# A change to a kernel

A Trainium2 kernel in raw Bass. Each change is traced through the code before it is run; then its result is given, and at the end why.

## The inputs

The reference program's inputs, by name, type and shape:

~~~text
x: float32 [1, 2048, 256]
ctx_1024: float32 [1, 1601, 256]
mask_Bx1xS2_bf1: bool [1, 1, 1601]
L0_attn_Wq: float32 [256, 256]
L0_attn_bq: float32 [256]
L0_attn_Wk: float32 [256, 256]
L0_attn_bk: float32 [256]
L0_attn_Wv: float32 [256, 256]
L0_attn_bv: float32 [256]
L0_attn_Wo: float32 [256, 256]
L0_attn_bo: float32 [256]
L0_attn_gamma: float32 [256]
L0_attn_beta: float32 [256]
L0_attn_W1: float32 [256, 1024]
L0_attn_b1: float32 [1024]
L0_attn_W2: float32 [1024, 256]
L0_attn_b2: float32 [256]
L0_xattn_Wq: float32 [256, 256]
L0_xattn_bq: float32 [256]
L0_xattn_Wk: float32 [256, 256]
L0_xattn_bk: float32 [256]
L0_xattn_Wv: float32 [256, 256]
L0_xattn_bv: float32 [256]
L0_xattn_Wo: float32 [256, 256]
L0_xattn_bo: float32 [256]
L0_ffn_wi: float32 [1024, 256]
L0_ffn_bi: float32 [1024]
L0_ffn_wo: float32 [256, 1024]
L0_ffn_bo: float32 [256]
L0_ffn_lora_A: float32 [8, 16, 256]
L0_ffn_lora_B: float32 [8, 1024, 16]
L0_ffn_gate_w: float32 [8, 256]
L0_ffn_gate_b: float32 [8]
L1_attn_qkv_w: float32 [768, 256]
L1_attn_qkv_b: float32 [768]
L1_attn_fc_w: float32 [256, 256]
L1_attn_fc_b: float32 [256]
L1_xattn_Wq: float32 [256, 256]
L1_xattn_bq: float32 [256]
L1_xattn_Wk: float32 [256, 256]
L1_xattn_bk: float32 [256]
L1_xattn_Wv: float32 [256, 256]
L1_xattn_bv: float32 [256]
L1_xattn_Wo: float32 [256, 256]
L1_xattn_bo: float32 [256]
L1_ffn_gate_w: float32 [256, 8]
L1_ffn_gate_b: float32 [8]
L1_ffn_w1: float32 [8, 256, 1024]
L1_ffn_b1: float32 [8, 1024]
L1_ffn_w2: float32 [8, 1024, 256]
L1_ffn_b2: float32 [8, 256]
~~~

## The kernel

This version passes the check below. Parts that the changes do not touch are left out, as marked.

~~~python
import concourse.bass as bass
from concourse import mybir
from contextlib import ExitStack
from functools import partial
F32 = mybir.dt.float32
BF16 = mybir.dt.bfloat16
U8 = mybir.dt.uint8
U32 = mybir.dt.uint32
I32 = mybir.dt.int32
ALU = mybir.AluOpType
ACT = mybir.ActivationFunctionType
AX = mybir.AxisListType
P = 128
S = 2048
D = 256
DT = D // P
NT = S // P
# ... lines 18 to 20 left out
SH = 16
COLUMNS = 32
NSH = D // SH
GH = 4
NG = NSH // GH
QC = 512
NQ = S // QC
QT = QC // P
DFF = 1024
FT = DFF // P
E = 8
R = 16
EXPERT_TILES = 2 * NT + E - 1
NEG = -1.0e30
# ... lines 35 to 39 left out
BAND = 64
BAND_PARTS = ((0, P, 0), (P, 3 * P, 0), (3 * P, QC, P))
class Attention:
    def __init__(self, kind, keys, head_dim):
        self.kind, self.keys, self.head_dim = kind, keys, head_dim
        self.tiles = keys // P + (1 if kind == "band" else 0)
        self.halves = head_dim // SH
        self.heads = GH // self.halves
        self.units = self.heads // 2
        self.pairs = [len(self.key_tiles(c)) for c in range(NQ)]
        self.pairs_group = sum(self.pairs)
        self.jobs = [self.heads * QT * len(self.max_chunks(QT * c)) for c in range(NQ)]
        self.jobs_group = sum(self.jobs)
    def key_tiles(self, c):
        if self.kind == "band":
            return list(range(QT // 2))
        if self.kind == "causal":
            return list(range(min(self.tiles, QT * (c + 1))))
        return list(range(self.tiles))
    def first_query(self, c, kt):
        return max(kt - QT * c, 0) * P if self.kind == "causal" else 0
    def key_start(self, i):
        if self.kind == "band":
            return min(max(i * P - BAND, 0), self.keys - P)
        return i * P
    def max_chunks(self, t):
        if self.kind == "band":
            lo, hi = max(t * P - BAND, 0), min((t + 1) * P + BAND, S)
            return [(lo, hi - lo)]
        end = min(self.keys, (t + 1) * P) if self.kind == "causal" else self.keys
        return [(k, min(QC, end - k)) for k in range(0, end, QC)]
def clear_semaphores(nc, held):
    nc.clear_and_free_semaphores(held)
    held.clear()
    nc.all_engine_barrier()
def constants(sb):
    c = {"semaphores": []}
    c["ident"] = sb("ident", [P, P], F32)
# ... lines 78 to 86 stand in the diff
    with ExitStack() as ctx:
        user = ctx.enter_context(nc.sbuf_tensor("user_mask", [1, CTX], U8))
        rows = ctx.enter_context(nc.sbuf_tensor("mask_rows", [1, 3, S], BF16))
        ones = ctx.enter_context(nc.sbuf_tensor("ones_bf", [P, P], BF16))
        done, s_x, s_user, s_rows, s_store, s_ones, s_ones_set, s_zeros = (
            ctx.enter_context(nc.semaphore(n)) for n in ("const_done", "load_x", "load_mask", "mask_rows",
                                                         "store_masks", "ones", "ones_set", "zeros"))
        block = ctx.enter_context(nc.Block())
        @block.sync
        def _(sp):
            sp.dma_start(user[:, :], t["mask"]).then_inc(s_user, 16)
# ... lines 98 to 108 left out
        def _(dve):
# ... lines 110 to 113 left out
            dve.memset(rows[:, 1, CTX:S], NEG).then_inc(s_rows, 1)
            dve.memset(rows[:, 2, CTX:S], NEG).then_inc(s_rows, 1)
            dve.wait_ge(s_user, 16)
            dve.tensor_scalar(rows[:, 2, 0:CTX], user[:, :], 1.0, -NEG, ALU.subtract,
                              ALU.mult).then_inc(s_rows, 1)
        @block.gpsimd
        def _(pool):
            n = 0
            def fill(dst, value):
                nonlocal n
                pool.memset(dst, value).then_inc(done, 1)
                n += 1
                pool.wait_ge(done, n)
            def select(dst, op, fill_value, base, pattern, mult):
                nonlocal n
                pool.affine_select(out=dst, in_=dst, compare_op=op, fill=fill_value, base=base, pattern=pattern,
                                   channel_multiplier=mult).then_inc(done, 1)
                n += 1
                pool.wait_ge(done, n)
            fill(v_grp[:, :, :, :], 1.0)
            for eye in (c["ident"], c["ident_bf"]):
# ... lines 135 to 155 stand in the diff
class RowNorm:
    def __init__(self, nc, name, sb, pb, sem, x_tok, x_fm, cst, gain=None):
        self.x_tok, self.x_fm, self.cst, self.gain = x_tok, x_fm, cst, gain
        self.stat = sb("rn_stat", [P, NT, 6], F32)
        self.mean_var = sb("rn_mean_var", [P, NT, 2], F32)
        self.std = sb("rn_std", [P, NT], F32)
        self.inv = sb("rn_inv", [P, NT], F32)
        self.ps = [pb(f"rn_ps{i}", [P, QC], F32) for i in range(2)] if x_fm is not None else None
        self.s_stat, self.s_mv, self.s_std, self.s_inv, self.s_x, self.s_turn, self.s_fm = map(
            sem, ("rn_stat", "rn_mv", "rn_std", "rn_inv", "rn_x", "rn_turn", "rn_fm"))
        self.per_tile = 3 if gain is not None else 1
# ... lines 167 to 170 left out
    def root(self, act, quad):
        q = slice(quad * 4, quad * 4 + 4)
# ... lines 173 to 175 left out
    def scale(self, dve, quad):
        q = slice(quad * 4, quad * 4 + 4)
# ... lines 178 to 202 left out
def load_stacks(sp, at, g, slot, q_st, k_st, parts_q, parts_k, s_load):
    for n, (qp, kp) in enumerate(zip(Q_PARTS, K_PARTS)):
        rows = slice(n, ROWS_SPLIT, len(Q_PARTS))
        for st, parts, part, length in ((q_st, parts_q, qp, S), (k_st, parts_k, kp, at.keys)):
            src = parts[part, bass.ds(g * GH * SH, GH * SH), 0:length]
            sp.dma_start(st[rows, bass.ds(slot, 1), :, 0:length],
                         src.rearrange("(o j d) n -> d o j n", d=SH, o=1)).then_inc(s_load, 16)
LOADS = 2 * len(Q_PARTS)
class GroupAhead:
    def __init__(self, nc, at, name, maxima, stacks, parts, s_load, mask, cst):
        self.at, self.maxima, self.stacks, self.parts, self.s_load, self.mask = at, maxima, stacks, parts, s_load, mask
        self.window = MaxStream.windows(at)[0]
        self.count = len(self.window.entries)
        self.turn_at = {x: c for (_, c), x in self.window.turn_at.items()}
        self.s_mask = nc.alloc_semaphore(f"{name}_mask")
        cst["semaphores"].append(self.s_mask)
    def start(self, sp):
        for slot in range(2):
            for j in range(GH):
                sp.dma_start(self.stacks[1][ROW_MASK:ROW_MASK + 1, slot, j, 0:self.at.keys],
# ... lines 223 to 226 left out
    def send(self, sp, x, s_read):
        self.maxima.send(sp, self.maxima.s_early, 0, self.turn_at[x], s_read, x + 1)
    def finish(self, sp):
        sp.wait_ge(self.s_mask, 16 * 2 * GH)
    def product(self, pe, x, bank, s_product):
# ... lines 232 to 234 left out
        self.maxima.product(pe, 0, self.window.entries[x], bank, s_product)
    def reduce(self, dve, x, bank, s_read, count):
        self.maxima.reduce(dve, 0, self.window.entries[x], bank, s_read, count)
class StepAhead:
    def __init__(self, nc, name, plan, maxima, q_st, cst):
        self.plan, self.maxima, self.q_st = plan, maxima, q_st
        self.count = plan.ahead
        self.turn_at = {x: s for s, x in plan.turn_entry.items() if x < plan.ahead}
        self.s_ones = nc.alloc_semaphore(f"{name}_ones")
# ... lines 244 to 247 left out
    def load(self, sp, part):
        self.maxima.load(sp, part)
    def send(self, sp, x, s_read):
        self.maxima.send(sp, self.turn_at[x], s_read, x + 1)
    def finish(self, sp):
        sp.wait_ge(self.s_ones, 16)
    def product(self, pe, x, bank, s_product):
        self.maxima.product(pe, x, bank, s_product)
    def reduce(self, dve, x, bank, s_read, count):
        self.maxima.reduce(dve, x, bank, s_read, count)
def project(nc, at, name, x_fm, kv_fm, kv_source, w, bias, v_bias, value_rows, parts_q, parts_k, ahead, cst,
# ... lines 259 to 261 left out
    first = len(units) // DT
# ... lines 263 to 269 left out
    with ExitStack() as ctx:
        def sb(n, shape, dt):
            return ctx.enter_context(nc.sbuf_tensor(f"{name}_{n}", shape, dt))
        def sem(n):
            cst["semaphores"].append(nc.alloc_semaphore(f"{name}_{n}"))
            return cst["semaphores"][-1]
# ... lines 276 to 287 left out
        s_vmm, s_vout, s_clear = sem("vmm"), sem("vout"), sem("clear")
        s_store = [sem(f"store{i}") for i in range(NS)]
        s_wk, s_wv, s_kv, s_pad = sem("wk"), sem("wv"), sem("kv"), sem("pad")
        block = ctx.enter_context(nc.Block())
        @block.sync
        def _(sp):
# ... lines 294 to 301 left out
            for u, (side, m, k, n) in enumerate(units):
                for x in ahead.turn_at:
                    if x in entries_after(u):
                        ahead.send(sp, x, s_read)
# ... lines 306 to 317 left out
            for x in ahead.turn_at:
                if x >= entries_after(len(units) - 1).stop:
                    ahead.send(sp, x, s_read)
# ... lines 321 to 324 left out
        def _(pe):
            def entries(some):
                for x in some:
# ... lines 328 to 342 left out
            for u, (side, m, k, n) in enumerate(units):
                if u == S // QC:
                    pe.wait_ge(s_wk, 16)
                    if kv_source is not None:
                        pe.wait_ge(s_kv, 16)
                        pe.wait_ge(s_pad, 1)
# ... lines 349 to 374 left out
        def _(pool):
            if kv_source is not None:
                pool.memset(kv_fm[:, :, CTX:CTXP], 0.0).then_inc(s_pad, 1)
                pool.wait_ge(s_pad, 1)
            if clear_values is not None:
                pool.memset(clear_values, 1.0).then_inc(s_clear, 1)
# ... lines 381 to 386 left out
        def _(dve):
# ... lines 388 to 394 left out
            def entries(some):
                for x in some:
                    dve.wait_ge(s_product, x + 1)
                    ahead.reduce(dve, x, ps_m[x % 2], s_read, x + 1)
            def v_tiles():
                if clear_values is not None:
                    dve.wait_ge(s_clear, 1)
# ... lines 402 to 421 left out
class MaxStream:
    AHEAD = {"full": 84, "causal": 64, "band": 14}
    @staticmethod
    def sequence(at, groups):
        out, waiting = [], []
        for dg in range(groups):
            for c in range(NQ):
                jobs = [(h, a, i, k, n) for h in range(at.heads) for a in range(QT)
                        for i, (k, n) in enumerate(at.max_chunks(QT * c + a))]
                for job in jobs:
                    out.append(("max", dg, c) + job + (job is jobs[-1],))
# ... lines 433 to 435 left out
                waiting.append((("turn", dg, c), 4))
        return out + [w for w, _ in waiting]
    @classmethod
    def windows(cls, at):
        one, two = cls.sequence(at, 1), cls.sequence(at, 2)
        ahead = cls.AHEAD[at.kind]
        return cls(one[:ahead]), cls(two[ahead:ahead + len(one)]), cls(one[ahead:])
    def __init__(self, entries):
        self.entries = entries
        self.turn_at = {e[1:3]: x for x, e in enumerate(entries) if e[0] == "turn"}
    def spread(self, at):
        starts = {(0, c): sum(at.pairs[:c]) for c in range(NQ)}
        starts[(1, 0)] = at.pairs_group
        due = [(max(starts[step] - 1.5, 1), x + 1) for step, x in self.turn_at.items() if step in starts]
# ... lines 450 to 459 left out
        self.places, done = [], 0
        for k in range(at.pairs_group):
# ... lines 462 to 466 left out
            self.places.append(row)
class BankRing:
    def __init__(self, at, body, end, turn_at, banks):
        self.banks = banks
        self.order = []
        for g in range(NG):
            stream, k = body if g < NG - 1 else end, 0
            for c in range(NQ):
                for i in range(at.pairs[c]):
                    self.order += [("max", g, x) for place in stream.places[k] for x in place]
                    if i == turn_at and g * NQ + c > 0:
# ... lines 478 to 489 left out
class Maxima:
    def __init__(self, nc, at, name, sb, stacks, cst):
        self.at, self.cst = at, cst
        self.q_st, self.k_st = stacks
        self.columns = at.heads * QT
# ... lines 495 to 497 left out
        self.early = len(MaxStream.windows(at)[0].turn_at)
        self.s_found = nc.alloc_semaphore(f"{name}_neg")
        self.s_early = nc.alloc_semaphore(f"{name}_early")
        self.s_sent = nc.alloc_semaphore(f"{name}_negd")
        cst["semaphores"] += [self.s_found, self.s_early, self.s_sent]
    def sent(self, engine, n):
        if type(n) is int and n < self.early:
            engine.wait_ge(self.s_early, 16 * self.at.heads * (n + 1))
        else:
            engine.wait_ge(self.s_sent, 16 * self.at.heads * (n + 1 - self.early))
    def product(self, pe, g, entry, bank, s_product):
        at, q_st, k_st, cst = self.at, self.q_st, self.k_st, self.cst
        dg, c = entry[1:3]
        if entry[0] == "turn":
            pe.wait_ge(self.s_found, (g + dg) * NQ + c + 1)
            pe.transpose(bank[:, :].bitcast(BF16)[0:self.columns, 0:P], self.neg[:, :],
                         cst["ident_bf"][:, :]).then_inc(s_product, 1)
            return
        h, a, i, k, w, last = entry[3:]
        t, slot = QT * c + a, (g + dg) % 2
        out = bank[:, 0:w]
        masked = at.kind == "band" or (at.kind == "causal" and k + w == (t + 1) * P)
        for half in range(at.halves):
            rows = ROW_MASK + 1 if half == 0 else ROWS_SPLIT
            j = at.halves * h + half
            for q in range(0, P, COLUMNS):
                start = t * P + q
                mm = pe.matmul(out[q:q + COLUMNS, :], q_st[0:rows, slot, j, start:start + COLUMNS],
                               k_st[0:rows, slot, j, k:k + w], start=(half == 0),
                               stop=(half == at.halves - 1 and not masked), skip_group_check=True)
        if masked:
            if at.kind == "band":
                m, edge = cst["band_q"][:, k - t * P + BAND:k - t * P + BAND + w], out
            else:
                m, edge = cst["causal_q"][:, :], bank[:, w - P:w]
            for q in range(0, P, COLUMNS):
                mm = pe.matmul(edge[q:q + COLUMNS, :], cst["ident_bf"][:, q:q + COLUMNS], m, start=False, stop=True,
                               skip_group_check=True)
        mm.then_inc(s_product, 1)
    def reduce(self, dve, g, entry, bank, s_read, count):
        dg, c = entry[1:3]
        n = (g + dg) * NQ + c
# ... lines 540 to 544 left out
        h, a, i, k, w, last = entry[3:]
        dve.tensor_reduce(self.part[:, h * QT + a, i:i + 1], bank[:, 0:w], AX.X, ALU.max).then_inc(s_read, 1)
        if last:
# ... lines 548 to 551 left out
    def send(self, queue, s_sent, slot, c, s_read, count):
        queue.wait_ge(s_read, count)
        for h in range(self.at.heads):
            queue.dma_start(self.q_st[ROW_MAX:ROW_MAX + 1, bass.ds(slot, 1), self.at.halves * h,
                                   c * QC:(c + 1) * QC],
                         self.row[h * QT:(h + 1) * QT, :]).then_inc(s_sent, 16)
def attend(nc, at, name, v_tok, parts_q, parts_k, o_tok, stacks, maxima, s_load, closing, cst, behind):
    scale = float(at.head_dim) ** -0.5
    HEADS, UNITS, HALVES = at.heads, at.units, at.halves
# ... lines 561 to 563 left out
    V_FIRST = 6 if at.kind == "band" else 2
    TURN_AT = 1 if at.kind == "band" else 2
    body.spread(at)
    end.spread(at)
    with ExitStack() as ctx:
        def sb(n, shape, dt):
            return ctx.enter_context(nc.sbuf_tensor(f"{name}_{n}", shape, dt))
        def pb(n, shape, dt):
            return ctx.enter_context(nc.psum_tensor(f"{name}_{n}", shape, dt))
        def sem(n):
            cst["semaphores"].append(nc.alloc_semaphore(f"{name}_{n}"))
            return cst["semaphores"][-1]
        inv_den = sb("inv_den", [P, QT, GH, 1], F32)
        o_raw = sb("o_raw", [P, QC], F32)
        prob = sb("prob", [P, 2, HEADS, QC], F32)
        ps_s = [pb(f"ps_s{i}", [P, 2, QC], F32) for i in range(2)]
# ... lines 580 to 585 stand in the diff
        s_msc = sem("msc")
        s_mred = sem("mred")
        s_ocopy = sem("ocopy")
        s_turn = sem("turn")
        s_inv = sem("inv")
        s_norm = sem("norm")
        block = ctx.enter_context(nc.Block())
        def pairs_before(g, c):
            return g * at.pairs_group + sum(at.pairs[:c])
        def entries_before(g):
            return g * total
        def slot(g):
            return g % 2
        @block.sync
        def _(sp):
            load_closing(sp, *closing)
            with sp.Fori(0, NG - 1) as g:
                sp.wait_ge(s_load, 16 * LOADS * (g + 1))
                sp.wait_ge(s_pv, 2 + pairs_before(g, 0))
                load_stacks(sp, at, g + 1, slot(g + 1), q_st, k_st, parts_q, parts_k, s_load)
            sp.wait_ge(s_pv, 2 + pairs_before(NG, 0))
            behind(sp)
        @block.gpsimd
        def _(pool):
            pool.sem_inc(s_prob, 2)
            pool.sem_inc(s_pv, 2)
            pool.sem_inc(s_ocopy, 1)
            pool.sem_inc(s_turn, 1)
            def group(g, stream):
                pool.wait_ge(s_pv, 2 + pairs_before(g, 0))
                for some in (slice(0, V_FIRST), slice(V_FIRST, at.tiles)):
# ... lines 617 to 624 stand in the diff
        def _(pe):
            def scores(g, c, k, kt, u, un, between):
                bank = ps_s[k % 2 if UNITS == 1 else u]
                pe.wait_ge(s_prob, un + 1)
                for hh in range(2):
# ... lines 630 to 639 stand in the diff
                                rows = ROW_MAX + 1 if half == 0 else ROWS_SPLIT
                                j = HALVES * h + half
                                for q in range(0, P, COLUMNS):
# ... lines 643 to 649 stand in the diff
                            key = kt * P + q
                            mm = pe.matmul(bank[q:q + COLUMNS, hh, q0:QC],
# ... lines 652 to 661 stand in the diff
            def times_v(g, c, i, k, kt):
                if i == 0:
                    pe.wait_ge(s_ocopy, g * NQ + c + 1)
                    if c == 0:
                        pe.wait_ge(s_vgrp, 2 * g + 1)
# ... lines 667 to 672 stand in the diff
                    for part, (lo, hi, q0) in enumerate(BAND_PARTS):
                        a = 2 * kt * P + q0
                        for j in range(GH):
                            mm = pe.matmul(ps_o[32 * j:32 * j + 32, a:a + hi - lo], v_grp[:, t + part, j, :],
                                           prob[:, k % 2, j // HALVES, lo:hi], start=(i == 0 and part == 0),
                                           stop=(i == n - 1), skip_group_check=True)
                else:
                    q0 = at.first_query(c, kt)
                    for j in range(GH):
                        mm = pe.matmul(ps_o[32 * j:32 * j + 32, q0:QC], v_grp[:, kt, j, :],
                                       prob[:, k % 2, j, q0:QC],
                                       start=(i == 0), stop=(i == n - 1), skip_group_check=True)
                mm.then_inc(s_pv, 1)
            def bank_free(step):
# ... lines 687 to 691 left out
                else:
                    pe.wait_ge(s_mred, entries_before(user[1]) + user[2] + 1)
# ... lines 694 to 701 left out
            def group(g, stream, before):
                k = 0
                for c in range(NQ):
                    n = g * NQ + c
                    maxima.sent(pe, n)
                    for i, kt in enumerate(at.key_tiles(c)):
                        places = [partial(entries, g, stream, place) for place in stream.places[k]]
                        for u in range(UNITS):
                            scores(g, c, k, kt, u, UNITS * (pairs_before(g, 0) + k) + u, places[u])
                        if UNITS == 1:
                            places[1]()
                        places[2]()
                        if before is not None:
                            times_v(*before)
                        places[3]()
                        if i == TURN_AT and n > 0:
                            turn_out(n - 1)
                        before = (g, c, i, k, kt)
                        k += 1
                return before
            def entries(g, stream, place):
                for x in place:
                    stream_entry(g, stream, x)
            def stream_entry(g, stream, x):
                ahead = [i for i, e in enumerate(stream.entries) if e[1] == 1]
# ... lines 727 to 730 left out
                maxima.product(pe, g, stream.entries[x], ring.bank(step), s_msc)
# ... lines 732 to 737 left out
        def _(act):
            def copy_o(g, c):
                n = g * NQ + c
                act.wait_ge(s_pv, 2 + pairs_before(g, c + 1))
                act.wait_ge(s_turn, n + 1)
                act.activation(o_raw[:, :], ps_o[:, :], ACT.Copy).then_inc(s_ocopy, 1)
            def group(g, first=False):
                k = 0
                for c in range(NQ):
                    for i in range(at.pairs[c]):
                        pair = pairs_before(g, 0) + k
                        act.wait_ge(s_pv, pair + (2 if k == 0 and at.pairs_group % 2 else 1))
                        for u in range(UNITS):
                            un = UNITS * pair + u
                            act.wait_ge(s_scores, un + 1)
                            bank = ps_s[k % 2 if UNITS == 1 else u]
                            q0 = at.first_query(c, at.key_tiles(c)[i])
                            act.activation(prob[:, k % 2, 2 * u:2 * u + 2, q0:QC], bank[:, :, q0:QC], ACT.Exp,
                                           scale=scale).then_inc(s_prob, 1)
# ... lines 757 to 759 left out
            act.wait_ge(s_prob, 2)
# ... lines 761 to 767 left out
        def _(dve):
            def normalise(g, c, like):
# ... lines 770 to 772 left out
                heads = bank[:, :].rearrange("p (a j d) -> p a j d", a=QT, j=GH)
# ... lines 774 to 776 left out
                dve.reciprocal(inv_den[:, :, :, :], heads[:, :, :, SH:SH + 1]).then_inc(s_inv, 1)
                dve.wait_ge(s_inv, n + 1)
                dve.tensor_tensor(o_tok[:, cc * QT:(cc + 1) * QT, bass.ds(gg * GH * SH, GH * SH)]
                                  .rearrange("p a (j d) -> p a j d", d=SH), heads[:, :, :, 0:SH],
                                  inv_den[:, :, :, :].to_broadcast((P, QT, GH, SH)), ALU.mult).then_inc(s_norm, 1)
            def group(g, stream, like):
                k = 0
                for c in range(NQ):
                    for i in range(at.pairs[c]):
                        for place in stream.places[k]:
                            for x in place:
                                count = entries_before(g) + x + 1
                                dve.wait_ge(s_msc, count)
                                maxima.reduce(dve, g, stream.entries[x], ring.bank(("max", like, x)), s_mred, count)
# ... lines 791 to 808 left out
def close_attention(nc, name, x_tok, dst, x_fm, o_tok, closing, keep, cst):
    with ExitStack() as ctx:
        def sb(n, shape, dt):
            return ctx.enter_context(nc.sbuf_tensor(f"{name}_{n}", shape, dt))
        def pb(n, shape, dt):
            return ctx.enter_context(nc.psum_tensor(f"{name}_{n}", shape, dt))
        def sem(n):
            cst["semaphores"].append(nc.alloc_semaphore(f"{name}_{n}"))
            return cst["semaphores"][-1]
# ... lines 818 to 821 left out
        s_turn, s_fm, s_mm, s_base, s_y = map(sem, ("turn", "fm", "mm", "base", "y"))
        norm = RowNorm(nc, name, sb, pb, sem, dst, x_fm, cst, gain)
        LAG = 7
        block = ctx.enter_context(nc.Block())
# ... lines 826 to 895 left out
        self.at, self.name, self.keep, self.mask = at, name, keep, mask
        self.parts_q, self.parts_k, self.values = parts_q, parts_k, values
class Plan:
    LEAD = 5
    TURN_AT = 2
    def __init__(self, segments):
        self.segments = segments
        self.steps = [(si, c, g) for si in range(len(segments)) for c in range(NQ) for g in range(NG)]
        self.pairs, self.first = [], []
        for s, (si, c, g) in enumerate(self.steps):
            self.first.append(len(self.pairs))
            self.pairs += [(s, i, kt) for i, kt in enumerate(segments[si].at.key_tiles(c))]
# ... lines 908 to 916 left out
    def place_entries(self):
        placed, waiting = [], []
        for s, (si, c, g) in enumerate(self.steps):
# ... lines 920 to 923 left out
            weight, all_weight = 0, sum(j[4] + 60 for j in jobs)
# ... lines 925 to 935 left out
        self.places = [[[] for _ in range(4)] for _ in range(self.total)]
# ... lines 937 to 990 left out
class StepMaxima:
    def __init__(self, nc, plan, name, sb, q_st, k_st, masks, cst):
        self.plan, self.cst, self.masks = plan, cst, masks
# ... lines 994 to 999 left out
        self.s_sent = nc.alloc_semaphore(f"{name}_negd")
        self.s_load = [nc.alloc_semaphore(f"{name}_load{i}") for i in range(3)]
        cst["semaphores"] += [self.s_found, self.s_sent] + self.s_load
# ... lines 1003 to 1007 left out
    def load(self, sp, s):
        si, c, g = self.plan.steps[s]
        seg = self.plan.segments[si]
        heads = slice(g * GH * SH, (g + 1) * GH * SH)
# ... lines 1012 to 1026 left out
    def product(self, pe, x, bank, s_product):
        entry = self.plan.entries[x]
        if entry[0] == "turn":
            pe.wait_ge(self.s_found, entry[1] + 1)
            pe.transpose(bank[:, :].bitcast(BF16)[0:GH * QT, 0:P], self.neg[:, :],
                         self.cst["ident_bf"][:, :]).then_inc(s_product, 1)
            return
        s, h, a, i, k, w, last = entry[1:]
# ... lines 1035 to 1040 left out
    def reduce(self, dve, x, bank, s_read, count):
        entry = self.plan.entries[x]
        if entry[0] == "turn":
            if entry[1] > 0:
                dve.wait_ge(self.s_sent, 16 * entry[1])
            dve.tensor_copy(self.row[:, :], bank[:, :].bitcast(BF16)[0:GH * QT, 0:P]).then_inc(s_read, 1)
            return
        s, h, a, i, k, w, last = entry[1:]
# ... lines 1049 to 1054 left out
    def send(self, sp, s, s_read, count):
        sp.wait_ge(s_read, count)
        start = (s % 4) * GH * QC
        sp.dma_start(self.queries[ROW_MAX:ROW_MAX + 1, start:start + GH * QC],
                     self.row[:, :]).then_inc(self.s_sent, 16)
# ... lines 1060 to 1066 left out
def decoder_attention(nc, name, plan, maxima, q_st, x_tok, x_fm, ctx_fm, t, cst):
# ... lines 1068 to 1070 left out
    last = len(plan.steps) - 1
    with ExitStack() as ctx:
        def sb(n, shape, dt):
            return ctx.enter_context(nc.sbuf_tensor(f"{name}_{n}", shape, dt))
        def sem(n):
            cst["semaphores"].append(nc.alloc_semaphore(f"{name}_{n}"))
            return cst["semaphores"][-1]
        inv_den = sb("inv_den", [P, QT, GH, 1], F32)
        o_raw = sb("o_raw", [P, QC], F32)
        prob = sb("prob", [P, 2, GH, QC], F32)
# ... lines 1081 to 1098 left out
        s_scores, s_prob, s_pv, s_msc, s_mred, s_ocopy, s_turn, s_inv_den, s_norm = map(
            sem, ("scores", "prob", "pv", "msc", "mred", "ocopy", "turn", "inv_den", "norm"))
        s_oturn, s_ofm, s_prod, s_base, s_y, s_stat, s_mv, s_std, s_inv, s_x, s_xturn, s_xfm = map(
            sem, ("oturn", "ofm", "prod", "base", "y", "stat", "mv", "std", "inv", "x", "xturn", "xfm"))
        s_w, s_ctx, s_wo, s_pad, s_ones, s_mm, s_exact, s_high, s_rest, s_mid, s_low, s_vmm, s_vout = map(
            sem, ("w", "ctx", "wo", "pad", "ones", "mm", "exact", "high", "rest", "mid", "low", "vmm", "vout"))
        s_store = [sem(f"store{i}") for i in range(2)]
        block = ctx.enter_context(nc.Block())
# ... lines 1107 to 1154 left out
        def _(pe):
            def bank_free(step):
# ... lines 1157 to 1159 left out
                kind = user[0]
                if kind == "max":
                    pe.wait_ge(s_mred, user[1] - plan.ahead + 1)
# ... lines 1163 to 1178 left out
            def scores(p, h):
                s, i, kt = plan.pairs[p]
                n = GH * p + h
                if n >= len(ps_s):
                    pe.wait_ge(s_prob, n - len(ps_s) + 1)
# ... lines 1184 to 1188 left out
            def times_v(p):
                s, i, kt = plan.pairs[p]
# ... lines 1191 to 1195 left out
                pe.wait_ge(s_prob, GH * (p + 1))
# ... lines 1197 to 1217 left out
            def out_product(step):
# ... lines 1219 to 1224 left out
                for m in range(DT):
                    for q in range(0, P, COLUMNS):
                        mm = pe.matmul(plan.bank(step)[q:q + COLUMNS, 0:D], o_fm[:, n % 2, m, q:q + COLUMNS],
                                       wo_sb[:, plan.chunks[k][0], m, :], start=(m == 0), stop=(m == DT - 1),
                                       skip_group_check=True)
# ... lines 1230 to 1238 left out
            def unit_product(step):
                side, m, k, n = plan.unit_list[step[1]]
                if step[1] == 0:
                    pe.wait_ge(s_w, 80)
                    pe.wait_ge(s_ctx, 16)
                    pe.wait_ge(s_pad, 1)
# ... lines 1245 to 1264 left out
            for p in range(plan.total + 32):
                if p < plan.total:
                    if plan.pairs[p][1] == 0:
                        maxima.loaded(pe, step_of(p))
                        pe.wait_ge(maxima.s_sent, 16 * (step_of(p) + 1))
# ... lines 1270 to 1295 left out
        def _(act):
# ... lines 1297 to 1301 left out
            def exponentials(p):
                for h in range(GH):
# ... lines 1304 to 1307 left out
                    act.activation(prob[:, p % 2, h, :], ps_s[n % len(ps_s)][:, :], ACT.Exp,
                                   scale=scale).then_inc(s_prob, 1)
# ... lines 1310 to 1357 left out
        def _(pool):
            bases = 0
            def base(si, n):
# ... lines 1361 to 1368 left out
            pool.memset(ctx_sb[:, :, CTX:CTXP], 0.0).then_inc(s_pad, 1)
# ... lines 1370 to 1387 left out
        def _(dve):
# ... lines 1389 to 1395 left out
            def normalise(s):
                si, c, g = plan.steps[s]
                k = s // NG
                heads = plan.bank(("out", s))[:, :].rearrange("p (a j d) -> p a j d", a=QT, j=GH)
# ... lines 1400 to 1404 left out
                dve.reciprocal(inv_den[:, :, :, :], heads[:, :, :, SH:SH + 1]).then_inc(s_inv_den, 1)
# ... lines 1406 to 1469 left out
def gelu_ffn(nc, name, x_tok, z_tok, x_fm, w1, b1, w2, b2, cst):
    with ExitStack() as ctx:
        def sb(n, shape, dt):
            return ctx.enter_context(nc.sbuf_tensor(f"{name}_{n}", shape, dt))
        def pb(n, shape, dt):
            return ctx.enter_context(nc.psum_tensor(f"{name}_{n}", shape, dt))
        def sem(n):
            cst["semaphores"].append(nc.alloc_semaphore(f"{name}_{n}"))
            return cst["semaphores"][-1]
# ... lines 1479 to 1485 left out
        s_w, s_w2, s_up, s_h, s_dn, s_y, s_base = map(sem, ("w", "w2", "up", "h", "dn", "y", "base"))
        norm = RowNorm(nc, name, sb, pb, sem, x_tok, x_fm, cst)
        block = ctx.enter_context(nc.Block())
# ... lines 1489 to 1563 left out
def route(nc, name, x_fm, gate_w, gate_b, cols, gates, top, sums, spread, cst, load_more=lambda sp: None):
    lora = cols > E
    with ExitStack() as ctx:
        def sb(n, shape, dt):
            return ctx.enter_context(nc.sbuf_tensor(f"{name}_{n}", shape, dt))
        def sem(n):
            cst["semaphores"].append(nc.alloc_semaphore(f"{name}_{n}"))
            return cst["semaphores"][-1]
# ... lines 1572 to 1586 left out
        block = ctx.enter_context(nc.Block())
# ... lines 1588 to 1666 left out
def lora_ffn(nc, name, x_tok, x_fm, gates, top, sums, spread, wi, bi, wo, bo, lora_b, cst):
    with ExitStack() as ctx:
        def sb(n, shape, dt):
            return ctx.enter_context(nc.sbuf_tensor(f"{name}_{n}", shape, dt))
        def sem(n):
            cst["semaphores"].append(nc.alloc_semaphore(f"{name}_{n}"))
            return cst["semaphores"][-1]
# ... lines 1674 to 1688 left out
        block = ctx.enter_context(nc.Block())
        UNITS = NQ * FT
# ... lines 1691 to 1698 left out
        def _(pe):
# ... lines 1700 to 1708 left out
            def second(u):
                c, f = divmod(u, FT)
                pe.wait_ge(s_h1, u + 1)
                pe.matmul(ps_h[u % 4][:, :], lb_sb[:, f * P:(f + 1) * P], spread[:, 1, c * QC:(c + 1) * QC],
                          start=False, stop=True, skip_group_check=True).then_inc(s_two, 1)
# ... lines 1714 to 1795 left out
def place_tokens(nc, name, x_tok, gates, slots, tile_expert, x_slots, s_zero, s_scatter, cst, load_more):
    C = 2 * NT
    with ExitStack() as ctx:
        def sb(n, shape, dt):
            return ctx.enter_context(nc.sbuf_tensor(f"{name}_{n}", shape, dt))
        def sem(n):
            cst["semaphores"].append(nc.alloc_semaphore(f"{name}_{n}"))
            return cst["semaphores"][-1]
        before = sb("before", [P, P], F32)
# ... lines 1805 to 1812 left out
        base = sb("base", [P, E], F32)
# ... lines 1814 to 1820 left out
        block = ctx.enter_context(nc.Block())
# ... lines 1822 to 1878 left out
        def _(pool):
# ... lines 1880 to 1883 left out
            pool.affine_select(out=before[:, :], in_=before[:, :], compare_op=ALU.is_ge, fill=0.0, base=-1,
                               pattern=[[1, P]], channel_multiplier=-1).then_inc(s_const, 1)
# ... lines 1886 to 1900 left out
def expert_ffn(nc, name, x_tok, top, slots, tile_expert, x_slots, y_slots, weights, s_expert, s_biases, s_scatter, out,
# ... lines 1902 to 1906 left out
    with ExitStack() as ctx:
        def sb(n, shape, dt):
            return ctx.enter_context(nc.sbuf_tensor(f"{name}_{n}", shape, dt))
        def sem(n):
            cst["semaphores"].append(nc.alloc_semaphore(f"{name}_{n}"))
            return cst["semaphores"][-1]
# ... lines 1913 to 1934 left out
        s_part, s_first, s_sum, s_out = map(sem, ("part", "first", "sum", "out"))
        s_two = [sem(f"two{i}") for i in range(DEPTH)]
        norm = RowNorm(nc, name, sb, None, sem, x_tok, None, cst)
        block = ctx.enter_context(nc.Block())
# ... lines 1939 to 1965 left out
        def _(pe):
# ... lines 1967 to 1985 left out
            def turn_h(i, first=False):
                for hh in range(HALF):
                    pe.wait_ge(s_hrow, HALF * i + hh + 1)
                    if not first:
                        pe.wait_ge(s_hcol, FT * i + FH * hh - FH)
# ... lines 1991 to 2057 left out
        def _(dve):
# ... lines 2059 to 2064 left out
            def copy_h(i, first=False):
                for hh in range(HALF):
                    dve.wait_ge(s_up, HALF * i + hh + 1)
                    if not first:
                        dve.wait_ge(s_hturn, HALF * i + hh - 1)
                    dve.tensor_copy(h_rows[:, hh, :], ps_h[hh][:, :]).then_inc(s_hrow, 1)
# ... lines 2071 to 2096 left out
def decoder_kernel(nc, t, out):
    nc.disable_value_cache = True
    with ExitStack() as ctx:
        def sb(name, shape, dt, c=ctx):
            return c.enter_context(nc.sbuf_tensor(name, shape, dt))
# ... lines 2102 to 2105 left out
        masks = nc.dram_tensor("key_masks", (3, S), BF16).ap()
# ... lines 2107 to 2111 left out
        cst = constants(sb)
# ... lines 2113 to 2118 left out
        def attention(at, name, kv_source, mask, keep, dst, gamma=None, beta=None, behind=lambda sp: None):
            with ExitStack() as c:
# ... lines 2121 to 2124 left out
                maxima = Maxima(nc, at, name, lambda n, shape, dt: sb(n, shape, dt, c), (q_st, k_st), cst)
# ... lines 2126 to 2162 left out
        with ExitStack() as c:
# ... lines 2164 to 2170 left out
            maxima = StepMaxima(nc, plan, "d1", lambda n, shape, dt: sb(n, shape, dt, c), q_st, k_st, masks, cst)
# ... lines 2172 to 2246 left out
~~~

## The check

Each version is built for the chip and then run in the instruction-level simulator with its race detector on. The run must end, and the outputs must be finite and agree with the reference within bounds. A version can fail by a data race, a semaphore race, a deadlock, NaN or inf, wrong values, a read of memory that it has not written, or a refusal by the build. The simulator fills memory that was never written with NaN and refuses most reads of bytes that still belong to an earlier tile. The race detector takes semaphore waits and drains, with what follows from them, as order. Queue order serves between TensorE's matmuls and transposes, except in the row-tile case below; on another engine it does not order a compute instruction's write after an earlier compute instruction's read, whatever the distance. It also counts as data races, when nothing orders them, two engines on one PSUM bank and 32-partition quadrant, reads included; two matmuls from different row tiles of one tiling mode into one bank and quadrant; and two Pool instructions in which different Q7 cores both read or both write the same 16 partitions, the cores being counted from each operand's start partition. A wait on an engine's compute instruction covers its earlier compute instructions. Most reads of SBUF or PSUM bytes last written under another tensor's name are refused, padding included.

## Change 1, to the kernel above

~~~diff
--- before.py
+++ after.py
@@ -78,9 +78,7 @@
     c["ident_bf"] = sb("ident_bf", [P, P], BF16)
     c["eps"] = sb("eps", [P, 1], F32)
     c["zeros"] = sb("zeros", [P, D], F32)
-    c["causal_k"] = sb("causal_k", [P, P], BF16)
     c["causal_q"] = sb("causal_q", [P, P], BF16)
-    c["band_k"] = sb("band_k", [P, 3, QC], BF16)
     c["band_q"] = sb("band_q", [P, 2 * P], BF16)
     return c
 def prepare(nc, t, c, x_tok, x_fm, masks, q_st, k_st, v_grp):
@@ -135,21 +133,8 @@
                 fill(eye[:, :], 0.0)
                 select(eye[:, :], ALU.not_equal, 1.0, 0, [[-1, P]], 1)
             fill(c["eps"][:, :], EPS)
-            fill(c["causal_k"][:, :], 0.0)
-            select(c["causal_k"][:, :], ALU.is_ge, NEG, 0, [[1, P]], -1)
             fill(c["causal_q"][:, :], 0.0)
             select(c["causal_q"][:, :], ALU.is_ge, NEG, 0, [[-1, P]], 1)
-            fill(c["band_k"][:, :, :], 0.0)
-            fill(c["band_k"][BAND:P, 1, 0:P], NEG)
-            fill(c["band_k"][0:BAND, 2, 3 * P:QC], NEG)
-            for v in range(3):
-                for b in range(4):
-                    block = c["band_k"][:, v, b * P:(b + 1) * P]
-                    shift = BAND if (v, b) in ((1, 0), (2, 3)) else 0
-                    if b % 2 == 0:
-                        select(block, ALU.is_ge, NEG, shift, [[-1, P]], 1)
-                    else:
-                        select(block, ALU.is_ge, NEG, shift, [[1, P]], -1)
             fill(c["band_q"][:, :], 0.0)
             select(c["band_q"][:, :], ALU.is_ge, NEG, 0, [[1, 2 * P]], -1)
             select(c["band_q"][:, :], ALU.is_ge, NEG, 2 * BAND, [[-1, 2 * P]], 1)
@@ -580,6 +565,10 @@
         ring = BankRing(at, body, end, TURN_AT, [pb(f"ps_m{i}", [P, QC], F32) for i in range(3)])
         ps_o = pb("ps_o", [P, QC], F32)
         s_scores = sem("scores")
+        s_clear, s_pad = sem("clear"), sem("pad")
+        cleared = [{"band": 2 + (c == 0 and kt == 0) + (QT * c + 2 * kt + 2 == NT),
+                    "causal": UNITS if kt >= QT * c else 0}[at.kind]
+                   for c in range(NQ) for kt in at.key_tiles(c)]
         s_prob = sem("prob")
         s_pv = sem("pv")
         s_vgrp = sem("vgrp")
@@ -617,8 +606,53 @@
                     pool.tensor_copy(v_grp[:, some, :, 0:SH],
                                      v_tok[:, some, bass.ds(g * GH * SH, GH * SH)]
                                      .rearrange("p t (j d) -> p t j d", d=SH)).then_inc(s_vgrp, 1)
-                for (dg, c), x in stream.turn_at.items():
-                    maxima.send(pool, maxima.s_sent, slot(g + dg), c, s_mred, entries_before(g) + x + 1)
+                k = 0
+                for c in range(NQ):
+                    for kt in at.key_tiles(c):
+                        if at.kind == "band":
+                            clear_outside_band(g, k, QT * c + 2 * kt)
+                        elif kt >= QT * c:
+                            clear_ahead_of_query(g, k, at.first_query(c, kt))
+                        for step, x in stream.turn_at.items():
+                            if any(x in place for place in stream.places[k]):
+                                send(g, step, x)
+                        k += 1
+            def send(g, step, x):
+                maxima.send(pool, maxima.s_sent, slot(g + step[0]), step[1], s_mred, entries_before(g) + x + 1)
+            def clear_ahead_of_query(g, k, q0):
+                for u in range(UNITS):
+                    pool.wait_ge(s_prob, 2 + UNITS * (pairs_before(g, 0) + k) + u + 1)
+                    edge = prob[:, k % 2, 2 * u:2 * u + 2, q0:q0 + P]
+                    pool.affine_select(out=edge, in_=edge, compare_op=ALU.is_ge, fill=0.0, base=0,
+                                       pattern=[[0, 2], [1, P]], channel_multiplier=-1).then_inc(s_clear, 1)
+            def clear_outside_band(g, k, t):
+                pool.wait_ge(s_prob, 2 + pairs_before(g, 0) + k + 1)
+                heads = prob[:, k % 2, :, :].rearrange("p h (b n) -> p h b n", b=4)
+                first, last = t == 0, t + 2 == NT
+                some, fits = slice(2 if first else 0, 3, 2), 1 if first else 2
+                pool.affine_select(out=heads[:, :, some, :], in_=heads[:, :, some, :], compare_op=ALU.is_ge,
+                                   fill=0.0, base=0, pattern=[[0, HEADS], [0, fits], [-1, P]],
+                                   channel_multiplier=1).then_inc(s_clear, 1)
+                some, fits = slice(1, 2 if last else 4, 2), 1 if last else 2
+                pool.affine_select(out=heads[:, :, some, :], in_=heads[:, :, some, :], compare_op=ALU.is_ge,
+                                   fill=0.0, base=0, pattern=[[0, HEADS], [0, fits], [1, P]],
+                                   channel_multiplier=-1).then_inc(s_clear, 1)
+                if first:
+                    pool.wait_ge(s_clear, g * sum(cleared) + sum(cleared[:k]) + 2)
+                    pool.memset(heads[BAND:P, :, 0, :], 0.0).then_inc(s_pad, 1)
+                    pool.wait_ge(s_pad, pads(g, k) + 1)
+                    pool.affine_select(out=heads[:, :, 0, :], in_=heads[:, :, 0, :], compare_op=ALU.is_ge, fill=0.0,
+                                       base=BAND, pattern=[[0, HEADS], [-1, P]],
+                                       channel_multiplier=1).then_inc(s_clear, 1)
+                if last:
+                    pool.wait_ge(s_clear, g * sum(cleared) + sum(cleared[:k]) + 2)
+                    pool.memset(heads[0:BAND, :, 3, :], 0.0).then_inc(s_pad, 1)
+                    pool.wait_ge(s_pad, pads(g, k) + 1)
+                    pool.affine_select(out=heads[:, :, 3, :], in_=heads[:, :, 3, :], compare_op=ALU.is_ge, fill=0.0,
+                                       base=BAND, pattern=[[0, HEADS], [1, P]],
+                                       channel_multiplier=-1).then_inc(s_clear, 1)
+            def pads(g, k):
+                return 2 * g + (0 if k == 0 else 1)
             for g in range(NG):
                 group(g, body if g < NG - 1 else end)
         @block.tensor
@@ -630,10 +664,6 @@
                     h = 2 * u + hh
                     if at.kind == "band":
                         t = QT * c + 2 * kt
-                        edge = 1 if t == 0 else 2 if t + 2 == NT else 0
-                        for q in range(0, P, COLUMNS):
-                            pe.matmul(bank[q:q + COLUMNS, hh, :], cst["ident_bf"][:, q:q + COLUMNS],
-                                      cst["band_k"][:, edge, :], start=True, stop=True, skip_group_check=True)
                         for n, (lo, hi, q0) in enumerate(BAND_PARTS):
                             key, qs = at.key_start(t + n), t * P + q0
                             for half in range(HALVES):
@@ -643,7 +673,8 @@
                                     mm = pe.matmul(bank[q:q + COLUMNS, hh, lo:hi],
                                                    k_st[0:rows, bass.ds(slot(g), 1), j, key + q:key + q + COLUMNS],
                                                    q_st[0:rows, bass.ds(slot(g), 1), j, qs:qs + hi - lo],
-                                                   start=False, stop=True, skip_group_check=True)
+                                                   start=(half == 0), stop=(half == HALVES - 1),
+                                                   skip_group_check=True)
                     else:
                         q0 = at.first_query(c, kt)
                         for q in range(0, P, COLUMNS):
@@ -652,10 +683,6 @@
                                            k_st[0:ROW_MAX + 1, bass.ds(slot(g), 1), h, key:key + COLUMNS],
                                            q_st[0:ROW_MAX + 1, bass.ds(slot(g), 1), h, c * QC + q0:(c + 1) * QC],
                                            start=True, stop=True, skip_group_check=True)
-                        if at.kind == "causal" and kt >= QT * c:
-                            for q in range(0, P, COLUMNS):
-                                mm = pe.matmul(bank[q:q + COLUMNS, hh, q0:q0 + P], cst["ident_bf"][:, q:q + COLUMNS],
-                                               cst["causal_k"][:, :], start=False, stop=True, skip_group_check=True)
                     if hh == 0:
                         between()
                 mm.then_inc(s_scores, 1)
@@ -667,6 +694,8 @@
                 if c == (1 if at.kind == "band" else 0) and i == (0 if at.kind == "band" else V_FIRST):
                     pe.wait_ge(s_vgrp, 2 * g + 2)
                 pe.wait_ge(s_prob, 2 + UNITS * (pairs_before(g, 0) + k + 1))
+                if cleared[k]:
+                    pe.wait_ge(s_clear, g * sum(cleared) + sum(cleared[:k + 1]))
                 n = at.pairs[c]
                 if at.kind == "band":
                     t = QT * c + 2 * kt
~~~

### Trace

1. The hunks in order.
- `constants`: drops the SBUF tensors `causal_k` and `band_k`.
- `prepare`: drops their Pool fills and selects on `done`.
- `attend`: adds the semaphores `s_clear` and `s_pad` and the list `cleared`.
- Pool `group`: adds in-place selects and memsets on `prob` and moves the `maxima.send` calls into the pair loop.
- PE band `scores`: drops the identity matmul that opened each `ps_s` bank. The score matmuls now take `start=(half == 0)`.
- PE causal `scores`: drops the mask matmul.
- `times_v`: adds a wait on `s_clear`.

2. Removed constants. `fill` and `select` count `n` themselves, so `done` stays consistent inside Pool. Any consumer wait on a fixed `done` total would sit in lines that are left out. `causal_q` and `band_q` remain for `Maxima.product`. The removed PE blocks contain no waits. In the causal case `mm.then_inc(s_scores, 1)` now lands on the last score matmul.

3. The `cleared` list. The dict has only the keys "band" and "causal". A call of `attend` with kind "full" would raise a KeyError. The calls are left out.
- Band: `key_tiles` is [0, 1], so there are 8 pairs with t = 0, 2, ..., 14. `cleared` = [3,2,2,2,2,2,2,3], sum 18.
- The waits `s_prob >= 2 + pairs_before + k + 1` assume UNITS = 1. That means HEADS = 2 and HALVES = 2, which matches `prob[:, k % 2, j // HALVES, ...]`.
- Causal with UNITS = 2: pairs are [4,8,12,13], and each diagonal pair has `cleared` = 2.

4. PSUM flags in band scores. Does the `start=True` of part 1 spoil part 0? The Trainium skill page "PSUM — Partial Sum Buffer" states that a first matmul clears the written-bits of the whole bank on the quadrants it writes, and leaves the data alone.
- The order is part, then half, then q. Part 0 (columns 0:128) runs half 0 with start on quadrants 0 to 3, then half 1 accumulates.
- Part 1 (columns 128:384) then starts, and part 0 is already complete. Part 2 (columns 384:512) does the same.
- Each `hh` is `[P, 512]` fp32, 2 KiB, so it is its own bank.
- Columns 0:512 are all written before the Exp reads them, so the accumulation holds.

5. Unmasked exponentials. The row max comes from masked products, while the Exp now also sees masked keys. An inf needs (score − max)·scale above about 88. With scale 32^-0.5 or 0.25 that is a raw gap of several hundred. This depends on the data and is unlikely. The select also replaces those elements with 0.0.

6. Pool select against the Exp that writes `prob`. `s_prob` starts at 2.
- Band g=0, k=0 waits for 3, which is the first Exp. k=7 waits for 10, and g=1, k=0 waits for 11.
- Causal k=0 waits for 3 (u=0) and 4 (u=1).
- Each value is exactly the count of the producing activation.

7. `times_v` against the selects. Band k=0 waits `s_clear >= 3`, k=1 waits 5, and k=7 waits 18. g=1, k=0 waits 21. All increments come from Pool, and a wait covers its earlier compute instructions, including the memsets. ACT rewrites `prob[:, k % 2]` for pair k+2 after `s_pv >= pair + 1`. For pair 2 that is 3, the `times_v` of pair 0, which itself waited for `s_clear`. The write after the select is therefore ordered through PE.

8. Neighbours on Pool. The check counts as a race two Pool instructions in which different Q7 cores both read or both write the same 16 partitions, with cores counted from each operand's start partition.
- `pool.memset(heads[BAND:P, :, 0, :], 0.0)` starts at partition 64, so core 0 writes partitions 64 to 79. The selects start at partition 0, where core 4 writes those partitions.
- Before the memset: `pool.wait_ge(s_clear, ... + 2)` is 2 for g=0, k=0 and 20 for g=1. That covers both selects of the pair and all of Pool's earlier compute.
- After the memset: `pool.wait_ge(s_pad, pads(g, k) + 1)` gives 1 for g=0, k=0, then 2 for k=7, then 3 for g=1, k=0. Each matches the memset count.
- The `last` memset starts at partition 0, so its cores match. For g=0 its wait is 0 + 15 + 2 = 17, which is correct.
- The other selects touch disjoint blocks (0 and 2 against 1 and 3) or disjoint heads, and all start at partition 0.
- The same `prob` slot two pairs later is reached only after `s_prob`, through ACT and PE.

9. Mask values.
- Block 0 at an interior t has keys from tP − 64 and queries tP + n. It keeps |p − 64 − n| ≤ 64, which is p ≥ n. The select computes p − n ≥ 0.
- Block 1 has keys from tP + 64 and keeps n − p ≥ 0. Blocks 2 and 3 repeat this for query tile t+1.
- For `first`, `slice(2,3,2)` is block 2 only. Block 0 zeroes partitions 64 and up and keeps 64 + p − n ≥ 0, as the old `shift` did.
- For `last`, `slice(1,2,2)` is block 1 only. Block 3 zeroes partitions 0:64 and keeps 64 + n − p ≥ 0.
- Causal keeps n − p ≥ 0, as `causal_k` did.
- The denominator column sees the same zeros.
- All operands are SBUF fp32, which is legal for Pool. The operands have three free dimensions, with patterns of matching length.

10. Can the moved sends deadlock? Pool now waits on `s_prob` of pair k where it clears that pair, and then on `s_mred` for a turn entry placed at k.
- PE issues `places[k]` during pair k. In that pair only `times_v(k−1)` needs `s_clear`, and Pool issued that clear in trip k−1.
- PE's `maxima.sent(pe, n)` for step c needs the send placed at an earlier pair k′. Pool reaches it at the latest after the Exp of k′, which needs `times_v(k′−2)` and earlier clears.
- A turn placed at or after the start of its own step would already block PE in the old code, because PE issues the turn product itself.
- DVE's waits on `s_sent` concern earlier turns, which Pool sends in order.
- At a group boundary Pool waits `s_pv >= 2 + pairs_before(g, 0)`. That needs `times_v` of the last pair of g−1, which PE issues after the scores of pair 0, and its clear was issued before the wait.
- Is every turn in some place? PE executes entries only through `places`, so each turn is sent exactly once.
- The lines of `spread` that fill `places` are left out.

11. Semaphore counts and ordering. Each `attend` call adds two semaphores, and the total cannot be formed from the printed lines. The sends move later in Pool's program with the same `s_mred` wait, so they only gain order. Does the `s_sent` wait become ambiguous? Send n+1 follows a turn reduce whose guarding lines are left out and unchanged.

12. Weighing. No printed line yields a certain fault. The residual risks, in order, are:
- a build failure from kind "full" or from the semaphore count;
- an overflow in the unmasked Exp;
- a send order problem in unseen lines.

The riskiest new access is the memset that starts at partition 64 between full-partition selects. It is closed by `pool.wait_ge(s_clear, ... + 2)` before it and `pool.wait_ge(s_pad, pads(g, k) + 1)` after it. The version is expected to pass.

Verdict before the run: it passes the check (chance of passing: 72 in 100).

### Result

The version passed the check. It also gave the right result on a Trainium2 chip.

## Why change 1 passed

A near version failed with a data race:

~~~text
RaceCondition: Serialization hazard (Pool instruction with Q7 core 4 writing SBUF partitions 64-79 then Pool instruction with Q7 core 0 writing SBUF partitions 64-79): the earlier instruction is Pool instruction #36 and engine Pool is only synchronized with Pool instructions through #32 when the current instruction issues; two Q7 cores both reading, or both writing, the same 16 SBUF partitions at the same time can corrupt data and hang the Pool engine (seen on trn2 hardware). Make the Pool engine wait for the earlier instruction's completion before it issues the current one.
Earlier instruction:
[cut]
~~~

From that version to this one:

~~~diff
--- before.py
+++ after.py
@@ -639,4 +639,5 @@
                                    channel_multiplier=-1).then_inc(s_clear, 1)
                 if first:
+                    pool.wait_ge(s_clear, g * sum(cleared) + sum(cleared[:k]) + 2)
                     pool.memset(heads[BAND:P, :, 0, :], 0.0).then_inc(s_pad, 1)
                     pool.wait_ge(s_pad, pads(g, k) + 1)
@@ -645,4 +646,5 @@
                                        channel_multiplier=1).then_inc(s_clear, 1)
                 if last:
+                    pool.wait_ge(s_clear, g * sum(cleared) + sum(cleared[:k]) + 2)
                     pool.memset(heads[0:BAND, :, 3, :], 0.0).then_inc(s_pad, 1)
                     pool.wait_ge(s_pad, pads(g, k) + 1)
~~~

The most exposed new access is `pool.memset(heads[BAND:P, :, 0, :], 0.0)`. It starts at partition 64, and the check counts Q7 cores from the operand's start partition, so core 0 writes partitions 64-79. The two `affine_select` calls before it start at partition 0, where core 4 writes those partitions.

The deciding rule comes from the check and the message: two Pool instructions in which different cores both write the same 16 partitions need a wait, even when their columns are disjoint. `pool.wait_ge(s_clear, g * sum(cleared) + sum(cleared[:k]) + 2)` supplies it. The value is 2 at g=0, k=0, which covers both selects.

The near version lacked that wait and failed with "core 4 writing SBUF partitions 64-79 then ... core 0 writing SBUF partitions 64-79". The message does not name the pair; it is likely one of those selects and this memset. On trn2 this has been seen to corrupt data and hang the engine, as the message says; the near version was not run on a chip. The matching wait under `last` guards a memset that starts at partition 0, where the cores agree, so it is likely not needed for this rule (not run).

The Trainium skill page "GPSIMD Engine Reference" agrees that consecutive Pool instructions are no barrier between cores.

The trace in hindsight. The forecast was right. Step 8 decided it: it found the memset starting at partition 64, applied the Q7 core rule, and closed it with the `s_clear` wait before (2, 20, and 17 under `last`) and the `s_pad` wait after (1, 2, 3). No step that the verdict rests on is shown false. Step 9 is wrong in one detail: the select in `clear_ahead_of_query` and the selects on block 0 under `first` and block 3 under `last` have two free dimensions, not three; their patterns have two entries, so the lengths still match. Steps 2, 3, 10 and 11 rested on left-out lines (the consumers of `done`, the calls of `attend`, the filling of `places`, the semaphore total), and step 5 on a guess about the data. The result settles these doubts: no KeyError for kind "full", no semaphore shortage, no deadlock from the moved sends, and finite outputs for these inputs.

To carry over. When a change adds a Pool instruction whose operand starts at a different partition than its Pool neighbours, check for a wait on the neighbour's completion on both sides, even where the columns are disjoint.
